# A change to a kernel

A Trainium2 kernel in raw Bass. Each change is traced through the code before it is run; then its result is given, and at the end why.

## The inputs

From the reference program:

~~~python
kernel_name = 'mk_adj_ffn_d1_adj_r2_f9a23a'
~~~

The reference program's inputs, by name, type and shape:

~~~text
x: float32 [64, 128, 128]
adj: int32 [128, 128]
L0_gnn_W: float32 [4, 128, 32]
L0_gnn_a: float32 [4, 64]
L0_ffn_Wr: float32 [128, 8]
L0_ffn_br: float32 [8]
L0_ffn_W1: float32 [8, 128, 256]
L0_ffn_b1: float32 [8, 256]
L0_ffn_W2: float32 [8, 256, 128]
L0_ffn_b2: float32 [8, 128]
L0_ffn_gamma: float32 [128]
L0_ffn_beta: float32 [128]
~~~

## The kernel

This version passes the check below. Parts that the changes do not touch are left out, as marked.

~~~python
from contextlib import ExitStack
import concourse.bass as bass
from concourse import mybir
F32 = mybir.dt.float32
BF16 = mybir.dt.bfloat16
U32 = mybir.dt.uint32
I32 = mybir.dt.int32
ALU = mybir.AluOpType
ACT = mybir.ActivationFunctionType
AX = mybir.AxisListType
P = 128
HEADS, HS = 4, 32
COLS = HS + 2
WHC = HEADS * COLS
PARTS = 3
GRP = 4
EPS = 1e-5
ALPHA = 0.2
MASK = -float(2 ** 53)
R_EI, R_HOT, R_EJ, R_MAX = 0, PARTS, PARTS + PARTS * HEADS, 2 * PARTS + PARTS * HEADS
def gat_moe_kernel(nc, x, adj, gat_w, gat_a, wr, br, w1, b1, w2, b2, gamma, beta,
                   ident_c, select_c, onehot_c, ej_dram, em_dram, id_dram, tw_dram, out):
    NB = x.shape[0]
    E, _, FF = w1.shape
    FC = FF // P
    GROUPS = NB // GRP
    HALF = NB // 2
    HCOLS = HALF * HEADS
    CAP = float(-(-NB * P * 5 // (4 * E)))
    SLOTW = FF + FC
    with ExitStack() as ctx:
        def sb(name, shape, dt=F32):
            return ctx.enter_context(nc.sbuf_tensor(name, shape, dt))
        def sem(name):
            return ctx.enter_context(nc.semaphore(name))
        X = sb("X", [P, NB * P])
        WH = sb("WH", [P, NB * WHC])
        ROWS = sb("ROWS", [P, NB * 512], BF16)
        LX = sb("LX", [P, NB * P], BF16)
        ident = sb("ident", [P, P])
        identb = sb("identb", [P, P], BF16)
        ident4 = sb("ident4", [P, 512], BF16)
        mask4 = sb("mask4", [P, 512], BF16)
        selects = sb("selects", [P, 3 * P], BF16)
        sel_ej, sel_max, sel_b2 = (selects[:, P * n:P * n + P] for n in range(3))
        wx = sb("wx", [P, WHC])
        stats = sb("stats", [P, 2, GRP * 6])
        mv = sb("mv", [P, 2, GRP * 2])
        rstd = sb("rstd", [P, 2, GRP])
        mv2 = sb("mv2", [P, NB * 2])
        rstd2 = sb("rstd2", [P, NB])
        neg_half = sb("neg_half", [P, GRP])
        slot_a = sb("slot_a", [P, 2, 512])
        slot_b = sb("slot_b", [P, 2, 512])
        mx = sb("mx", [P, NB * HEADS])
        parts = sb("parts", [P, 2 * PARTS, P], BF16)
# ... lines 57 to 66 left out
        zs = sb("zs", [P, 2, 512])
        zsum = sb("zsum", [P, NB])
        onehotf, selectf = lre[:, 0, :], lre[:, 1, 0:3 * P]
        abc, wa = dif[:, 0, 0:2 * P], dif[:, 1, 0:2 * P]
        onehot = prb[:, 0, 0:256].bitcast(BF16)
        adji, maskf = hexp[:, 0, 0:P].bitcast(I32), hexp[:, 1, 0:P]
        table_at = 0
        def table(words, rows=NB * 3 // 4):
# ... lines 75 to 93 left out
        ones = sb("ones", [P, P])
        ids = sb("ids", [1, 2 * NB], U32)
        wtok = sb("wtok", [P, 2 * NB])
        PS = ctx.enter_context(nc.psum_tensor("PS", [P, 8, 512], F32))
        ld_x = [sem("ld_x0"), sem("ld_x1")]
        ld_c, ld_adj, ld_w, ld_f = sem("ld_c"), sem("ld_adj"), sem("ld_w"), sem("ld_f")
        setup_done = sem("setup_done")
        zeroed, hot_cast, hot_laid = sem("zeroed"), sem("hot_cast"), sem("hot_laid")
        consts, chain, wx_ready, ones_set = sem("consts"), sem("chain"), sem("wx_ready"), sem("ones_set")
        b1_turned, b1_laid = sem("b1_turned"), sem("b1_laid")
        b2_parts, b2_zero, b2_laid = sem("b2_parts"), sem("b2_zero"), sem("b2_laid")
        a_stats, a_mv, a_rstd = sem("a_stats"), sem("a_mv"), sem("a_rstd")
        a_xn, a_xnT, a_xT, a_wh, a_kept = sem("a_xn"), sem("a_xnT"), sem("a_xT"), sem("a_wh"), sem("a_kept")
        s_parts, s_turned, s_kept = sem("s_parts"), sem("s_turned"), sem("s_kept")
        ej_out, ej_rows, em_out, em_rows = sem("ej_out"), sem("ej_rows"), sem("em_out"), sem("em_rows")
        t_ps, t_mx = sem("t_ps"), sem("t_mx")
        x_ps, x_mp, x_l, x_d, x_p, x_av = (sem(f"x_{n}") for n in ("ps", "mp", "l", "d", "p", "av"))
        x_rec, x_hn, x_hm, x_he, x_el, x_x1 = (sem(f"x_{n}") for n in ("rec", "hn", "hm", "he", "el", "x1"))
        x_st, x_mv, x_kmv, x_keep, x_rs, x_z, x_zt, x_ze, x_zm = (
            sem(f"x_{n}") for n in ("st", "mv", "kmv", "keep", "rs", "z", "zt", "ze", "zm"))
        r_mm, r_sub, r_exp, r_top, r_dram, r_load = (sem(f"r_{n}") for n in ("mm", "sub", "exp", "top", "dram", "load"))
        f_w, f_h, f_g, f_p, f_z, f_r1, f_r, f_st = (
            sem(f"f_{n}") for n in ("w", "h", "g", "p", "z", "r1", "r", "st"))
        f_mv, f_rs, f_y, f_xb, f_o = (sem(f"f_{n}") for n in ("mv", "rs", "y", "xb", "o"))
        stored = [sem("stored0"), sem("stored1")]
        ln_x = X[:, :]
        def wait(eng, s, n):
            if isinstance(n, int) and n <= 0:
                return
            eng.wait_ge(s, n)
        def wait_apart(eng, s, n):
            if not isinstance(n, int):
                eng.reg_alu(counts[eng], n - 1, 1, ALU.add)
                n = counts[eng]
                eng.wait_ge(setup_done, 1)
                eng.wait_ge(setup_done, 1)
            wait(eng, s, n)
        def groups(eng, step, lo, hi, peel, drain):
            for n in range(lo, lo + peel):
                step(n, n % 2)
            with eng.Fori((lo + peel) // 2, hi // 2) as i:
                for q in range(2):
                    step(i * 2 + q, q)
            for n in range(hi, hi + drain):
                step(n, n % 2)
        def due(n, lo=0, hi=GROUPS):
            return not isinstance(n, int) or lo <= n < hi
        def at(n, width, count=1):
            return bass.ds(n * width, width * count)
        def batches(tile, b, count=GRP):
            return tile[:, at(b, P, count)]
# ... lines 145 to 149 left out
        def y_of(q, k, j):
            return PS[:, 4 + 2 * q + k // 2, ((k % 2) * 2 + j) * P:((k % 2) * 2 + j + 1) * P]
        def hid(k):
            return prb[:, k, :] if k < 2 else hexp[:, k - 2, :]
# ... lines 154 to 157 left out
        block = ctx.enter_context(nc.Block())
        @block.sync
        def _(sp):
            for c in range(2):
                b = c * HALF
                sp.dma_start(ln_x[:, b * P:(b + HALF) * P].rearrange("p (b f) -> p b f", f=P),
                             x[b:b + HALF].rearrange("b p f -> p b f")).then_inc(ld_x[c], 16)
                if c == 0:
                    sp.dma_start(wx[:, :].rearrange("p (h c) -> p h c", c=COLS)[:, :, 0:HS],
                                 gat_w.rearrange("h f d -> f h d")).then_inc(ld_w, 16)
                    sp.dma_start(abc[:, :], gat_a.rearrange("h d -> (h d)").partition_broadcast(P)).then_inc(ld_w, 16)
                    sp.dma_start(ident[:, :], ident_c).then_inc(ld_c, 16)
                    sp.dma_start(selectf[:, :], select_c).then_inc(ld_c, 16)
                    sp.dma_start(onehotf[:, :], onehot_c).then_inc(ld_c, 16)
                    sp.dma_start(adji[:, :], adj).then_inc(ld_adj, 16)
            sp.wait_ge(hot_cast, 1)
            sp.wait_ge(zeroed, 2)
            hot = onehot[R_HOT:R_EJ, :].unsqueeze(1).to_broadcast([R_EJ - R_HOT, NB, 512])
            sp.dma_start(ROWS[R_HOT:R_EJ, :].rearrange("p (b c) -> p b c", c=512), hot).then_inc(hot_laid, 16)
            for c in range(2):
                rows = slice(c * HCOLS, (c + 1) * HCOLS)
                sp.wait_ge(s_kept, c + 1)
                sp.dma_start(ej_dram[:, rows, :].rearrange("p r t -> r p t"), partsT[:, 0:PARTS, :]).then_inc(ej_out, 16)
                sp.wait_ge(ej_out, 16 * (c + 1))
                sp.dma_start(ROWS[R_EJ:R_MAX, c * HALF * 512:(c + 1) * HALF * 512],
                             ej_dram[:, rows, :].rearrange("p r t -> p (r t)")).then_inc(ej_rows, 16)
                for p in range(PARTS):
                    r0 = R_HOT + HEADS * p
                    sp.dma_start(LX[r0:r0 + HEADS, c * HALF * P:(c + 1) * HALF * P].rearrange("h (b t) -> h b t", t=P),
                                 ej_dram[p, rows, :].rearrange("(b h) t -> h b t", h=HEADS)).then_inc(ej_rows, 16)
            for c in range(2):
                rows = slice(c * HCOLS, (c + 1) * HCOLS)
                cols = slice(c * HALF * 512, (c + 1) * HALF * 512)
# ... lines 191 to 193 left out
                for k, r0 in ((0, R_EI), (1, R_MAX)):
                    sp.dma_start(ROWS[r0:r0 + PARTS, cols],
                                 em_dram[PARTS * k:PARTS * k + PARTS, rows, :].rearrange("p r t -> p (r t)")
                                 ).then_inc(em_rows, 16)
            sp.wait_ge(x_mp, NB * 3 // 4)
            sp.dma_start(b2f[:, :], b2.rearrange("e d -> (e d)").partition_broadcast(1)).then_inc(ld_f, 16)
            sp.dma_start(b1rows[:, :], b1.rearrange("e (c p) -> (e c) p", p=P)).then_inc(ld_f, 16)
            sp.dma_start(wrt[:, :], wr).then_inc(ld_f, 16)
# ... lines 202 to 226 left out
        def _(pool):
            as3 = lambda v: v.rearrange("p (b f) -> p b f", f=P)
            def inverse_std(n, q, done):
                nc.gpsimd.tensor_scalar(rstd[:, q, :], mv[:, q, 1:2 * GRP:2], EPS, None, ALU.add).then_inc(done, 1)
                wait(pool, done, 2 * n + 1)
                nc.gpsimd.tensor_tensor(rstd[:, q, :], rstd[:, q, :], neg_half[:, :], ALU.pow).then_inc(done, 1)
            def normalise(n, dst, mean, inv, done):
                wide = lambda v: v.unsqueeze(2).to_broadcast([P, GRP, P])
                nc.gpsimd.tensor_tensor(as3(dst), as3(batches(X, n * GRP)), wide(mean), ALU.subtract).then_inc(done, 1)
                wait_apart(pool, done, 2 * n + 1)
                nc.gpsimd.tensor_tensor(as3(dst), as3(dst), wide(inv), ALU.mult).then_inc(done, 1)
            rows32 = ROWS[:, :].bitcast(U32)
            nc.gpsimd.memset(neg_half[:, :], -0.5).then_inc(setup_done, 1)
            pool.wait_ge(setup_done, 1)
            nc.gpsimd.memset(rows32[:, NB * 128:], 0).then_inc(zeroed, 1)
            def a_step(n, q):
                wait_apart(pool, a_mv, GRP * (n + 1))
                inverse_std(n, q, a_rstd)
                wait(pool, a_rstd, 2 * (n + 1))
                wait_apart(pool, a_xnT, n - 1)
                normalise(n, slot_a[:, q, :], mv[:, q, 0:2 * GRP:2], rstd[:, q, :], a_xn)
            groups(pool, a_step, 0, GROUPS, 2, 0)
            def x_step(n, q):
                if due(n - 2):
                    g = n - 2
                    wait_apart(pool, x_el, g + 1)
                    nc.gpsimd.tensor_tensor(batches(X, g * GRP), batches(X, g * GRP), elu[:, q, :],
                                            ALU.add).then_inc(x_x1, 1)
                    wait_apart(pool, x_mv, GRP * (g + 1))
                    inverse_std(g, q, x_rs)
                    wait(pool, x_rs, 2 * (g + 1))
                    wait_apart(pool, x_zt, g - 1)
                    normalise(g, zs[:, q, :], mv[:, q, 0:2 * GRP:2], rstd[:, q, :], x_z)
                    nc.gpsimd.tensor_copy(rstd2[:, at(g, GRP)], rstd[:, q, :]).then_inc(x_keep, 1)
# ... lines 261 to 277 left out
        def _(dve):
            linked = [0]
            def link(ins):
                linked[0] += 1
                ins.then_inc(chain, 1)
                dve.wait_ge(chain, linked[0])
            rows32 = ROWS[:, :].bitcast(U32)
            nc.vector.memset(LX[:, :].bitcast(U32), 0).then_inc(ones_set, 1)
            dve.wait_ge(ones_set, 1)
            nc.vector.memset(LX[0:PARTS, :], 1.0).then_inc(ones_set, 1)
            nc.vector.memset(rows32[:, 0:NB * 128], 0).then_inc(zeroed, 1)
            nc.vector.memset(ones[:, :], 1.0).then_inc(ones_set, 1)
            dve.wait_ge(ld_c, 48)
            nc.vector.tensor_copy(identb[:, :], ident[:, :]).then_inc(consts, 1)
            nc.vector.tensor_copy(ident4[:, :].rearrange("p (r c) -> p r c", c=P),
# ... lines 293 to 307 left out
            def group_stats(n, q, source, done, done_mv, read, used, uses):
                wait(dve, read, GRP * (n - 1))
                for k in range(GRP):
                    nc.vector.bn_stats(stats[:, q, 6 * k:6 * k + 6], source(k)).then_inc(done, 1)
                wait(dve, done, GRP * (n + 1))
                wait_apart(dve, used, uses)
                for k in range(GRP):
                    nc.vector.bn_aggr(mv[:, q, 2 * k:2 * k + 2], stats[:, q, 6 * k:6 * k + 6]).then_inc(done_mv, 1)
            def a_step(n, q):
                if isinstance(n, int) and n == 0:
                    dve.wait_ge(ld_x[0], 16)
                    dve.wait_ge(ld_x[1], 16)
                group_stats(n, q, lambda k: batches(X, n * GRP + k, 1), a_stats, a_mv, a_mv, a_xn, 2 * (n - 1))
            groups(dve, a_step, 0, GROUPS, 2, 0)
            def split(values, first):
                v3 = lambda v: v.rearrange("p (n o) -> p n o", o=1)
                link(nc.vector.tensor_copy(v3(parts[:, first, :]), values))
                link(nc.vector.tensor_tensor(v3(res1[:, :]), values, v3(parts[:, first, :]), ALU.subtract))
                link(nc.vector.tensor_copy(parts[:, first + 1, :], res1[:, :]))
                nc.vector.tensor_tensor(parts[:, first + 2, :], res1[:, :], parts[:, first + 1, :],
                                        ALU.subtract).then_inc(s_parts, 1)
            for c in range(2):
                dve.wait_ge(a_kept, GROUPS * (c + 1))
                if c:
                    dve.wait_ge(s_turned, c)
# ... lines 333 to 337 left out
                nc.vector.tensor_copy(partsT[:, 0:PARTS, :].rearrange("p a b -> p (a b)"),
                                      PS[:, 7, 0:PARTS * P // 2].bitcast(BF16)).then_inc(s_kept, 1)
                link(nc.vector.memset(ej, 1.0))
            def t_step(n, q):
                for k in range(GRP):
                    b = n * GRP + k
                    wait(dve, t_ps, b + 1)
                    nc.vector.tensor_reduce(mx[:, at(b, HEADS)], PS[:, k, :].rearrange("p (h j) -> p h j", j=P),
                                            AX.X, ALU.max).then_inc(t_mx, 1)
            groups(dve, t_step, 0, GROUPS, 2, 0)
            for c in range(2):
                dve.wait_ge(t_mx, NB)
                dve.wait_ge(s_turned, 2 + c)
                s3 = lambda v: v.rearrange("p (n o) -> p n o", o=1)
                mc = mx[:, c * HCOLS:(c + 1) * HCOLS]
# ... lines 353 to 355 left out
                link(nc.vector.scalar_tensor_tensor(lr, top, 1 / ALPHA, top, ALU.mult, ALU.max))
                link(nc.vector.scalar_tensor_tensor(rmax, mc, MASK / 2, lr, ALU.is_ge, ALU.mult))
                link(nc.vector.tensor_scalar(low, mc, MASK / 2, -MASK, ALU.is_lt, ALU.mult))
                link(nc.vector.tensor_tensor(s3(eir), s3(low), ei, ALU.add))
                split(s3(eir), 0)
                dve.wait_ge(s_parts, 2 + 2 * c + 1)
                split(s3(rmax), PARTS)
                dve.wait_ge(s_turned, 2 + c + 1)
                dve.wait_ge(ej_out if c == 0 else em_out, 32 if c == 0 else 16)
                nc.vector.tensor_copy(partsT[:, :, :].rearrange("p a b -> p (a b)"),
                                      PS[:, 7, 0:PARTS * P].bitcast(BF16)).then_inc(s_kept, 1)
            def pair(u, half, g, q):
                bank = 4 + half
                avp = PS[:, bank, 0:2 * HEADS * (HS + 1)].rearrange("p (n c) -> p n c", c=HS + 1)
                wait(dve, x_av, 2 * u + 2)
                if not isinstance(u, int) or u >= 2:
                    wait(dve, x_hn, u - 1)
                nc.vector.reciprocal(rec[:, half, :].rearrange("p (n o) -> p n o", o=1), avp[:, :, HS:HS + 1]).then_inc(x_rec, 1)
                wait(dve, x_rec, u + 1)
                if half == 0:
                    wait(dve, x_el, g - 1)
                nc.vector.tensor_tensor(
                    slot_a[:, q, half * 256:half * 256 + 256].rearrange("p (n d) -> p n d", d=HS), avp[:, :, 0:HS],
                    rec[:, half, :].unsqueeze(2).to_broadcast([P, 2 * HEADS, HS]), ALU.mult).then_inc(x_hn, 1)
            def x_step(n, q):
                for k in range(GRP):
                    b = n * GRP + k
                    if due(n):
                        wait(dve, x_l, b + 1)
                        wait(dve, x_mp, b + 1)
                        wait(dve, x_p, b - 1)
                        nc.vector.tensor_tensor(dif[:, k % 2, :], lre[:, k % 2, :], PS[:, 2 + k % 2, :],
                                                ALU.add).then_inc(x_d, 1)
                    if k == 0 and due(n - 1):
                        pair(2 * n - 2, 0, n - 1, 1 - q)
                    if k == 0 and due(n - 2):
                        g = n - 2
                        wait(dve, x_he, g + 1)
                        wait(dve, x_x1, g - 1)
                        nc.vector.scalar_tensor_tensor(elu[:, q, :], hexp[:, q, :], -1.0, slot_a[:, q, :],
                                                       ALU.add, ALU.max).then_inc(x_el, 1)
                    if k == 1 and due(n - 4):
                        g = n - 4
                        wait(dve, x_ze, g + 1)
                        zt = WH[:, at(g, GRP * WHC)].rearrange("p (b c) -> p b c", c=WHC)[:, :, 0:P]
                        nc.vector.tensor_reduce(zsum[:, at(g, GRP)], zt, AX.X, ALU.add).then_inc(x_zm, 1)
                    if k == 2 and due(n - 1):
                        pair(2 * n - 1, 1, n - 1, 1 - q)
                        wait(dve, x_hn, 2 * n)
                        wait(dve, x_he, n - 2)
                        nc.vector.tensor_scalar(slot_b[:, 1 - q, :], slot_a[:, 1 - q, :], 0.0, None,
                                                ALU.min).then_inc(x_hm, 1)
                    if k == 3 and due(n - 2):
                        g = n - 2
                        wait(dve, x_x1, g + 1)
                        group_stats(g, q, lambda j: batches(X, g * GRP + j, 1), x_st, x_mv, x_mv, x_keep, g - 1)
                        wait(dve, x_mv, GRP * (g + 1))
                        nc.vector.tensor_copy(mv2[:, at(g, 2 * GRP)], mv[:, q, :]).then_inc(x_kmv, 1)
# ... lines 414 to 498 left out
            groups(dve, f_step, 0, GROUPS, 4, 2)
        @block.scalar
        def _(act):
            nc.scalar.preload_act_table(ACT.Exp)
            def a_step(n, q):
                if due(n):
                    wait(act, a_xnT, n + 1)
                    wait(act, a_wh, n - 1)
                    nc.scalar.activation(slot_b[:, q, :], PS[:, q, :], ACT.Identity).then_inc(a_xT, 1)
                if due(n - 1):
                    g, r = n - 1, 1 - q
                    wait(act, a_wh, g + 1)
                    for j in range(2):
                        nc.scalar.activation(WH[:, at(g * 2 + j, 2 * WHC)], PS[:, 2 + 2 * r + j, 0:2 * WHC],
                                             ACT.Identity).then_inc(a_kept, 1)
            groups(act, a_step, 0, GROUPS, 2, 1)
            def x_step(n, q):
                for k in range(GRP):
                    b = n * GRP + k
                    if due(n):
                        wait(act, x_ps, b + 1)
                        wait(act, x_d, b - 1)
                        nc.scalar.activation(lre[:, k % 2, :], PS[:, k % 2, :], ACT.Relu,
                                             scale=1 / ALPHA - 1).then_inc(x_l, 1)
                    if not isinstance(b, int) or 1 <= b <= NB:
                        wait(act, x_d, b)
                        wait(act, x_av, b - 2)
                        nc.scalar.activation(prb[:, (k + 1) % 2, :], dif[:, (k + 1) % 2, :], ACT.Exp,
                                             scale=ALPHA).then_inc(x_p, 1)
                    if k == 3 and due(n - 1):
                        wait(act, x_hm, n)
                        wait(act, x_el, n - 2)
                        nc.scalar.activation(hexp[:, 1 - q, :], slot_b[:, 1 - q, :], ACT.Exp).then_inc(x_he, 1)
                    if k == 3 and due(n - 3):
                        g, r = n - 3, 1 - q
                        wait(act, x_zt, g + 1)
                        zt = WH[:, at(g, GRP * WHC)].rearrange("p (b c) -> p b c", c=WHC)[:, :, 0:P]
                        nc.scalar.activation(zt, PS[:, 6 + r, :].rearrange("p (b f) -> p b f", f=P),
                                             ACT.Identity).then_inc(x_ze, 1)
# ... lines 538 to 567 left out
        def _(pe):
            pe.wait_ge(ld_c, 48)
            pe.wait_ge(wx_ready, 2)
            def a_step(n, q):
                if due(n):
                    wait(pe, a_xn, 2 * (n + 1))
                    wait(pe, a_xT, n - 1)
                    for k in range(GRP):
                        last = nc.tensor.transpose(PS[:, q, k * P:k * P + P], slot_a[:, q, k * P:k * P + P], ident[:, :])
                    last.then_inc(a_xnT, 1)
                if due(n - 1):
                    g, r = n - 1, 1 - q
                    wait(pe, a_xT, g + 1)
                    wait(pe, a_kept, 2 * (g - 1))
                    for k in range(GRP):
                        last = nc.tensor.matmul(PS[:, 2 + 2 * r + k // 2, (k % 2) * WHC:(k % 2 + 1) * WHC],
                                                slot_b[:, r, k * P:k * P + P], wx[:, :], start=True, stop=True)
                    last.then_inc(a_wh, 1)
            groups(pe, a_step, 0, GROUPS, 2, 1)
            def turn(count):
                psb = PS[:, 7, :].bitcast(BF16)
                for p in range(count):
                    last = nc.tensor.transpose(psb[:, p * P:p * P + P], parts[:, p, :], identb[:, :])
                last.then_inc(s_turned, 1)
            pe.wait_ge(consts, 4)
            for c in range(2):
                pe.wait_ge(s_parts, c + 1)
                wait(pe, s_kept, c)
                turn(PARTS)
            pe.wait_ge(hot_laid, 16)
            pe.wait_ge(ej_rows, 16 * 8)
            def t_step(n, q):
                for k in range(GRP):
                    b = n * GRP + k
                    wait(pe, t_mx, b - 3)
                    if isinstance(b, int) and b < GRP:
                        pe.wait_ge(a_kept, 2 * GROUPS)
                    nc.tensor.matmul(PS[:, k, :], identb[:, :], mask4[:, :], start=True, stop=False)
                    nc.tensor.matmul(PS[:, k, :], sel_ej, ROWS[:, at(b, 512)], start=False, stop=True).then_inc(t_ps, 1)
            groups(pe, t_step, 0, GROUPS, 2, 0)
            for c in range(2):
                pe.wait_ge(s_parts, 2 + 2 * (c + 1))
                pe.wait_ge(s_kept, 2 + c)
                turn(2 * PARTS)
            pe.wait_ge(s_kept, 4)
            pe.wait_ge(em_rows, 16 * 4)
            pe.wait_ge(ones_set, 3)
            pe.wait_ge(t_mx, NB)
            def attend(b, k, half, bank):
                wait(pe, x_p, b + 1)
                for h in range(HEADS):
                    o = half * HEADS * (HS + 1) + h * (HS + 1)
                    v = WH[:, bass.ds(b * WHC + h * COLS, HS + 1)]
                    last = nc.tensor.matmul(PS[:, bank, o:o + HS + 1], prb[:, k % 2, h * P:h * P + P], v,
                                            start=True, stop=True)
                last.then_inc(x_av, 1)
            def x_step(n, q):
                for k in range(GRP):
                    b = n * GRP + k
                    if due(n):
                        wait(pe, x_l, b - 1)
                        nc.tensor.matmul(PS[:, k % 2, :], mask4[:, 0:P], ident4[:, :], start=True, stop=False)
                        nc.tensor.matmul(PS[:, k % 2, :], LX[:, at(b, P)], ROWS[:, at(b, 512)],
                                         start=False, stop=True).then_inc(x_ps, 1)
                        wait(pe, x_d, b - 1)
                        nc.tensor.matmul(PS[:, 2 + k % 2, :], mask4[:, 0:P], ident4[:, :], start=True, stop=False)
                        nc.tensor.matmul(PS[:, 2 + k % 2, :], LX[:, at(b, P)], ROWS[:, at(b, 512)], start=False, stop=False)
                        nc.tensor.matmul(PS[:, 2 + k % 2, :], sel_max, ROWS[:, at(b, 512)],
                                         start=False, stop=True).then_inc(x_mp, 1)
                    if not isinstance(b, int) or 2 <= b < NB + 2:
                        if k < 2:
                            if k == 0:
                                wait(pe, x_hn, 2 * n - 2)
                            attend(b - 2, k, k % 2, 5)
                        else:
                            if k == 2:
                                wait(pe, x_hn, 2 * n - 1)
                            attend(b - 2, k, k % 2, 4)
                if due(n - 3):
                    g, r = n - 3, 1 - q
                    wait(pe, x_z, 2 * (g + 1))
                    wait(pe, x_ze, g - 1)
                    for k in range(GRP):
                        last = nc.tensor.transpose(PS[:, 6 + r, k * P:k * P + P], zs[:, r, k * P:k * P + P], ident[:, :])
                    last.then_inc(x_zt, 1)
            groups(pe, x_step, 0, GROUPS, 4, 4)
            pe.wait_ge(x_d, NB)
            pe.wait_ge(ld_f, 16 * (7 + FC))
# ... lines 656 to 659 left out
            nc.tensor.matmul(PS[0:NB, 1, 0:E], ones[0:NB, 0:NB], rt[:, 2, :], start=True, stop=True).then_inc(r_mm, 1)
            pe.wait_ge(r_load, 32)
            pe.wait_ge(b2_laid, 16)
            def f_step(n, q):
                for k in range(GRP):
                    if due(n):
                        b = n * GRP + k
# ... lines 667 to 693 left out
def constants(heads, parts):
    import numpy as np
    select = np.zeros((P, 3 * P), np.float32)
    select[R_EJ:R_EJ + parts, 0:P] = 1
    select[R_MAX:R_MAX + parts, P:2 * P] = -1
    select[0:parts, 2 * P:3 * P] = 1
    onehot = np.zeros((P, heads * P), np.float32)
    for p in range(parts):
        for h in range(heads):
            onehot[R_HOT + heads * p + h, h * P:(h + 1) * P] = 1
    return {"c_ident": np.eye(P, dtype=np.float32), "c_select": select, "c_onehot": onehot}
_INS = ["x", "adj", "L0_gnn_W", "L0_gnn_a", "L0_ffn_Wr", "L0_ffn_br", "L0_ffn_W1", "L0_ffn_b1", "L0_ffn_W2",
        "L0_ffn_b2", "L0_ffn_gamma", "L0_ffn_beta"]
def kernel(**inputs):
# ... lines 708 to 713 left out
    for name in _INS:
        a = _np.ascontiguousarray(inputs[name])
        arrays[f"in_{name}"] = a
        args.append(nc.dram_tensor(f"in_{name}", a.shape, _mybir.dt.from_np(a.dtype), kind="ExternalInput").ap())
    for name, a in constants(HEADS, PARTS).items():
        arrays[name] = a
        args.append(nc.dram_tensor(name, a.shape, _mybir.dt.from_np(a.dtype), kind="ExternalInput").ap())
    nb = inputs["x"].shape[0]
    for name, shape, dt in (("ej_dram", (PARTS, nb * HEADS, P), BF16), ("em_dram", (2 * PARTS, nb * HEADS, P), BF16),
                            ("id_dram", (nb, 2), U32), ("tw_dram", (nb, 2), F32)):
        args.append(nc.dram_tensor(name, shape, dt, kind="Internal").ap())
    args.append(nc.dram_tensor("out_0", (nb, P, P), F32, kind="ExternalOutput").ap())
# ... lines 726 to 729 left out
~~~

## The check

Each version is built for the chip and then run in the instruction-level simulator with its race detector on. The run must end, and the outputs must be finite and agree with the reference within bounds. A version can fail by a data race, a semaphore race, a deadlock, NaN or inf, wrong values, a read of memory that it has not written, or a refusal by the build. The simulator fills memory that was never written with NaN and refuses most reads of bytes that still belong to an earlier tile. The race detector takes semaphore waits and drains, with what follows from them, as order. Queue order serves between TensorE's matmuls and transposes, except in the row-tile case below; on another engine it does not order a compute instruction's write after an earlier compute instruction's read, whatever the distance. It also counts as data races, when nothing orders them, two engines on one PSUM bank and 32-partition quadrant, reads included; two matmuls from different row tiles of one tiling mode into one bank and quadrant; and two Pool instructions in which different Q7 cores both read or both write the same 16 partitions, the cores being counted from each operand's start partition. A wait on an engine's compute instruction covers its earlier compute instructions. Most reads of SBUF or PSUM bytes last written under another tensor's name are refused, padding included.

## Change 1, to the kernel above

~~~diff
--- before.py
+++ after.py
@@ -17,7 +17,7 @@
 EPS = 1e-5
 ALPHA = 0.2
 MASK = -float(2 ** 53)
-R_EI, R_HOT, R_EJ, R_MAX = 0, PARTS, PARTS + PARTS * HEADS, 2 * PARTS + PARTS * HEADS
+R_EJ, R_EI, R_HOT, R_MAX = 0, PARTS, 2 * PARTS, 2 * PARTS + PARTS * HEADS
 def gat_moe_kernel(nc, x, adj, gat_w, gat_a, wr, br, w1, b1, w2, b2, gamma, beta,
                    ident_c, select_c, onehot_c, ej_dram, em_dram, id_dram, tw_dram, out):
     NB = x.shape[0]
@@ -25,9 +25,11 @@
     FC = FF // P
     GROUPS = NB // GRP
     HALF = NB // 2
+    HG = GROUPS // 2
     HCOLS = HALF * HEADS
     CAP = float(-(-NB * P * 5 // (4 * E)))
     SLOTW = FF + FC
+    X_LOADS = ((0, NB // 4), (NB // 4, HALF), (HALF, NB))
     with ExitStack() as ctx:
         def sb(name, shape, dt=F32):
             return ctx.enter_context(nc.sbuf_tensor(name, shape, dt))
@@ -50,6 +52,7 @@
         mv2 = sb("mv2", [P, NB * 2])
         rstd2 = sb("rstd2", [P, NB])
         neg_half = sb("neg_half", [P, GRP])
+        zero = sb("zero", [P, 1])
         slot_a = sb("slot_a", [P, 2, 512])
         slot_b = sb("slot_b", [P, 2, 512])
         mx = sb("mx", [P, NB * HEADS])
@@ -95,15 +98,17 @@
         ids = sb("ids", [1, 2 * NB], U32)
         wtok = sb("wtok", [P, 2 * NB])
         PS = ctx.enter_context(nc.psum_tensor("PS", [P, 8, 512], F32))
-        ld_x = [sem("ld_x0"), sem("ld_x1")]
+        ld_x = [sem(f"ld_x{n}") for n in range(len(X_LOADS))]
         ld_c, ld_adj, ld_w, ld_f = sem("ld_c"), sem("ld_adj"), sem("ld_w"), sem("ld_f")
         setup_done = sem("setup_done")
         zeroed, hot_cast, hot_laid = sem("zeroed"), sem("hot_cast"), sem("hot_laid")
         consts, chain, wx_ready, ones_set = sem("consts"), sem("chain"), sem("wx_ready"), sem("ones_set")
+        lx_zeroed, zero_set = sem("lx_zeroed"), sem("zero_set")
         b1_turned, b1_laid = sem("b1_turned"), sem("b1_laid")
         b2_parts, b2_zero, b2_laid = sem("b2_parts"), sem("b2_zero"), sem("b2_laid")
         a_stats, a_mv, a_rstd = sem("a_stats"), sem("a_mv"), sem("a_rstd")
-        a_xn, a_xnT, a_xT, a_wh, a_kept = sem("a_xn"), sem("a_xnT"), sem("a_xT"), sem("a_wh"), sem("a_kept")
+        a_xn_v, a_xn_p = sem("a_xn_v"), sem("a_xn_p")
+        a_xnT, a_xT, a_wh, a_kept = sem("a_xnT"), sem("a_xT"), sem("a_wh"), sem("a_kept")
         s_parts, s_turned, s_kept = sem("s_parts"), sem("s_turned"), sem("s_kept")
         ej_out, ej_rows, em_out, em_rows = sem("ej_out"), sem("ej_rows"), sem("em_out"), sem("em_rows")
         t_ps, t_mx = sem("t_ps"), sem("t_mx")
@@ -116,7 +121,8 @@
             sem(f"f_{n}") for n in ("w", "h", "g", "p", "z", "r1", "r", "st"))
         f_mv, f_rs, f_y, f_xb, f_o = (sem(f"f_{n}") for n in ("mv", "rs", "y", "xb", "o"))
         stored = [sem("stored0"), sem("stored1")]
-        ln_x = X[:, :]
+        ZSUM = 2 * HEADS * (HS + 1)
+        VB = GRP // 2
         def wait(eng, s, n):
             if isinstance(n, int) and n <= 0:
                 return
@@ -128,9 +134,11 @@
                 eng.wait_ge(setup_done, 1)
                 eng.wait_ge(setup_done, 1)
             wait(eng, s, n)
-        def groups(eng, step, lo, hi, peel, drain):
+        def groups(eng, step, lo, hi, peel, drain, between=None):
             for n in range(lo, lo + peel):
                 step(n, n % 2)
+            if between:
+                between()
             with eng.Fori((lo + peel) // 2, hi // 2) as i:
                 for q in range(2):
                     step(i * 2 + q, q)
@@ -158,28 +166,22 @@
         block = ctx.enter_context(nc.Block())
         @block.sync
         def _(sp):
-            for c in range(2):
-                b = c * HALF
-                sp.dma_start(ln_x[:, b * P:(b + HALF) * P].rearrange("p (b f) -> p b f", f=P),
-                             x[b:b + HALF].rearrange("b p f -> p b f")).then_inc(ld_x[c], 16)
-                if c == 0:
-                    sp.dma_start(wx[:, :].rearrange("p (h c) -> p h c", c=COLS)[:, :, 0:HS],
-                                 gat_w.rearrange("h f d -> f h d")).then_inc(ld_w, 16)
-                    sp.dma_start(abc[:, :], gat_a.rearrange("h d -> (h d)").partition_broadcast(P)).then_inc(ld_w, 16)
-                    sp.dma_start(ident[:, :], ident_c).then_inc(ld_c, 16)
-                    sp.dma_start(selectf[:, :], select_c).then_inc(ld_c, 16)
-                    sp.dma_start(onehotf[:, :], onehot_c).then_inc(ld_c, 16)
-                    sp.dma_start(adji[:, :], adj).then_inc(ld_adj, 16)
+            for c, (b, e) in enumerate(X_LOADS):
+                sp.dma_start(X[:, b * P:e * P].rearrange("p (b f) -> p b f", f=P),
+                             x[b:e].rearrange("b p f -> p b f")).then_inc(ld_x[c], 16)
             sp.wait_ge(hot_cast, 1)
             sp.wait_ge(zeroed, 2)
-            hot = onehot[R_HOT:R_EJ, :].unsqueeze(1).to_broadcast([R_EJ - R_HOT, NB, 512])
-            sp.dma_start(ROWS[R_HOT:R_EJ, :].rearrange("p (b c) -> p b c", c=512), hot).then_inc(hot_laid, 16)
+            hot = onehot[R_HOT:R_MAX, :].unsqueeze(1).to_broadcast([R_MAX - R_HOT, NB, 512])
+            sp.dma_start(ROWS[R_HOT:R_MAX, :].rearrange("p (b c) -> p b c", c=512), hot).then_inc(hot_laid, 16)
+            sp.wait_ge(lx_zeroed, 1)
+            one = onehot[R_EI:R_HOT, 0:P].unsqueeze(1).to_broadcast([PARTS, NB, P])
+            sp.dma_start(LX[R_EI:R_HOT, :].rearrange("p (b c) -> p b c", c=P), one).then_inc(hot_laid, 16)
             for c in range(2):
                 rows = slice(c * HCOLS, (c + 1) * HCOLS)
                 sp.wait_ge(s_kept, c + 1)
                 sp.dma_start(ej_dram[:, rows, :].rearrange("p r t -> r p t"), partsT[:, 0:PARTS, :]).then_inc(ej_out, 16)
                 sp.wait_ge(ej_out, 16 * (c + 1))
-                sp.dma_start(ROWS[R_EJ:R_MAX, c * HALF * 512:(c + 1) * HALF * 512],
+                sp.dma_start(ROWS[R_EJ:R_EI, c * HALF * 512:(c + 1) * HALF * 512],
                              ej_dram[:, rows, :].rearrange("p r t -> p (r t)")).then_inc(ej_rows, 16)
                 for p in range(PARTS):
                     r0 = R_HOT + HEADS * p
@@ -230,21 +232,24 @@
                 nc.gpsimd.tensor_scalar(rstd[:, q, :], mv[:, q, 1:2 * GRP:2], EPS, None, ALU.add).then_inc(done, 1)
                 wait(pool, done, 2 * n + 1)
                 nc.gpsimd.tensor_tensor(rstd[:, q, :], rstd[:, q, :], neg_half[:, :], ALU.pow).then_inc(done, 1)
-            def normalise(n, dst, mean, inv, done):
-                wide = lambda v: v.unsqueeze(2).to_broadcast([P, GRP, P])
-                nc.gpsimd.tensor_tensor(as3(dst), as3(batches(X, n * GRP)), wide(mean), ALU.subtract).then_inc(done, 1)
+            def normalise(n, dst, mean, inv, done, first=0):
+                wide = lambda v: v.unsqueeze(2).to_broadcast([P, GRP - first, P])
+                nc.gpsimd.tensor_tensor(as3(dst), as3(batches(X, n * GRP + first, GRP - first)), wide(mean),
+                                        ALU.subtract).then_inc(done, 1)
                 wait_apart(pool, done, 2 * n + 1)
                 nc.gpsimd.tensor_tensor(as3(dst), as3(dst), wide(inv), ALU.mult).then_inc(done, 1)
             rows32 = ROWS[:, :].bitcast(U32)
             nc.gpsimd.memset(neg_half[:, :], -0.5).then_inc(setup_done, 1)
+            nc.gpsimd.memset(zero[:, :], 0.0).then_inc(zero_set, 1)
             pool.wait_ge(setup_done, 1)
             nc.gpsimd.memset(rows32[:, NB * 128:], 0).then_inc(zeroed, 1)
             def a_step(n, q):
+                wait(pool, a_xn_v, VB * (n - 1))
                 wait_apart(pool, a_mv, GRP * (n + 1))
                 inverse_std(n, q, a_rstd)
                 wait(pool, a_rstd, 2 * (n + 1))
                 wait_apart(pool, a_xnT, n - 1)
-                normalise(n, slot_a[:, q, :], mv[:, q, 0:2 * GRP:2], rstd[:, q, :], a_xn)
+                normalise(n, slot_a[:, q, VB * P:], mv[:, q, 2 * VB:2 * GRP:2], rstd[:, q, VB:], a_xn_p, VB)
             groups(pool, a_step, 0, GROUPS, 2, 0)
             def x_step(n, q):
                 if due(n - 2):
@@ -281,11 +286,7 @@
                 linked[0] += 1
                 ins.then_inc(chain, 1)
                 dve.wait_ge(chain, linked[0])
-            rows32 = ROWS[:, :].bitcast(U32)
-            nc.vector.memset(LX[:, :].bitcast(U32), 0).then_inc(ones_set, 1)
-            dve.wait_ge(ones_set, 1)
-            nc.vector.memset(LX[0:PARTS, :], 1.0).then_inc(ones_set, 1)
-            nc.vector.memset(rows32[:, 0:NB * 128], 0).then_inc(zeroed, 1)
+            nc.vector.memset(LX[:, :].bitcast(U32), 0).then_inc(lx_zeroed, 1)
             nc.vector.memset(ones[:, :], 1.0).then_inc(ones_set, 1)
             dve.wait_ge(ld_c, 48)
             nc.vector.tensor_copy(identb[:, :], ident[:, :]).then_inc(consts, 1)
@@ -314,11 +315,18 @@
                 for k in range(GRP):
                     nc.vector.bn_aggr(mv[:, q, 2 * k:2 * k + 2], stats[:, q, 6 * k:6 * k + 6]).then_inc(done_mv, 1)
             def a_step(n, q):
-                if isinstance(n, int) and n == 0:
-                    dve.wait_ge(ld_x[0], 16)
-                    dve.wait_ge(ld_x[1], 16)
-                group_stats(n, q, lambda k: batches(X, n * GRP + k, 1), a_stats, a_mv, a_mv, a_xn, 2 * (n - 1))
-            groups(dve, a_step, 0, GROUPS, 2, 0)
+                for c, (b, _) in enumerate(X_LOADS):
+                    if isinstance(n, int) and n * GRP == b:
+                        dve.wait_ge(ld_x[c], 16)
+                if due(n):
+                    group_stats(n, q, lambda k: batches(X, n * GRP + k, 1), a_stats, a_mv, a_mv, a_xn_p, 2 * (n - 1))
+                if due(n - 1):
+                    wait(dve, a_xnT, n - 2)
+                    wait_apart(dve, a_rstd, 2 * n)
+                    for k in range(VB):
+                        nc.vector.tensor_scalar(slot_a[:, 1 - q, k * P:k * P + P], batches(X, (n - 1) * GRP + k, 1),
+                                                mv[:, 1 - q, 2 * k:2 * k + 1], rstd[:, 1 - q, k:k + 1], ALU.subtract,
+                                                ALU.mult).then_inc(a_xn_v, 1)
             def split(values, first):
                 v3 = lambda v: v.rearrange("p (n o) -> p n o", o=1)
                 link(nc.vector.tensor_copy(v3(parts[:, first, :]), values))
@@ -326,7 +334,7 @@
                 link(nc.vector.tensor_copy(parts[:, first + 1, :], res1[:, :]))
                 nc.vector.tensor_tensor(parts[:, first + 2, :], res1[:, :], parts[:, first + 1, :],
                                         ALU.subtract).then_inc(s_parts, 1)
-            for c in range(2):
+            def ej_parts(c):
                 dve.wait_ge(a_kept, GROUPS * (c + 1))
                 if c:
                     dve.wait_ge(s_turned, c)
@@ -338,15 +346,17 @@
                 nc.vector.tensor_copy(partsT[:, 0:PARTS, :].rearrange("p a b -> p (a b)"),
                                       PS[:, 7, 0:PARTS * P // 2].bitcast(BF16)).then_inc(s_kept, 1)
                 link(nc.vector.memset(ej, 1.0))
+            groups(dve, a_step, 0, HG, 2, 0)
+            groups(dve, a_step, HG, GROUPS, 4, 1, between=lambda: ej_parts(0))
+            ej_parts(1)
             def t_step(n, q):
                 for k in range(GRP):
                     b = n * GRP + k
                     wait(dve, t_ps, b + 1)
                     nc.vector.tensor_reduce(mx[:, at(b, HEADS)], PS[:, k, :].rearrange("p (h j) -> p h j", j=P),
                                             AX.X, ALU.max).then_inc(t_mx, 1)
-            groups(dve, t_step, 0, GROUPS, 2, 0)
-            for c in range(2):
-                dve.wait_ge(t_mx, NB)
+            def em_parts(c):
+                dve.wait_ge(t_mx, HALF * (c + 1))
                 dve.wait_ge(s_turned, 2 + c)
                 s3 = lambda v: v.rearrange("p (n o) -> p n o", o=1)
                 mc = mx[:, c * HCOLS:(c + 1) * HCOLS]
@@ -356,18 +366,29 @@
                 link(nc.vector.scalar_tensor_tensor(lr, top, 1 / ALPHA, top, ALU.mult, ALU.max))
                 link(nc.vector.scalar_tensor_tensor(rmax, mc, MASK / 2, lr, ALU.is_ge, ALU.mult))
                 link(nc.vector.tensor_scalar(low, mc, MASK / 2, -MASK, ALU.is_lt, ALU.mult))
+                link(nc.vector.scalar_tensor_tensor(rmax, low, 1 / ALPHA - 1, rmax, ALU.mult, ALU.add))
                 link(nc.vector.tensor_tensor(s3(eir), s3(low), ei, ALU.add))
                 split(s3(eir), 0)
                 dve.wait_ge(s_parts, 2 + 2 * c + 1)
                 split(s3(rmax), PARTS)
+            def em_keep(c):
                 dve.wait_ge(s_turned, 2 + c + 1)
                 dve.wait_ge(ej_out if c == 0 else em_out, 32 if c == 0 else 16)
                 nc.vector.tensor_copy(partsT[:, :, :].rearrange("p a b -> p (a b)"),
                                       PS[:, 7, 0:PARTS * P].bitcast(BF16)).then_inc(s_kept, 1)
+            groups(dve, t_step, 0, HG, 2, 0)
+            em_parts(0)
+            groups(dve, t_step, HG, GROUPS, 2, 0, between=lambda: em_keep(0))
+            em_parts(1)
+            em_keep(1)
+            def keep_sums(g):
+                nc.vector.tensor_copy(zsum[:, at(g, GRP)], PS[:, 4, ZSUM:ZSUM + GRP]).then_inc(x_zm, 1)
             def pair(u, half, g, q):
                 bank = 4 + half
                 avp = PS[:, bank, 0:2 * HEADS * (HS + 1)].rearrange("p (n c) -> p n c", c=HS + 1)
                 wait(dve, x_av, 2 * u + 2)
+                if half == 0 and due(g - 3):
+                    keep_sums(g - 3)
                 if not isinstance(u, int) or u >= 2:
                     wait(dve, x_hn, u - 1)
                 nc.vector.reciprocal(rec[:, half, :].rearrange("p (n o) -> p n o", o=1), avp[:, :, HS:HS + 1]).then_inc(x_rec, 1)
@@ -386,19 +407,18 @@
                         wait(dve, x_p, b - 1)
                         nc.vector.tensor_tensor(dif[:, k % 2, :], lre[:, k % 2, :], PS[:, 2 + k % 2, :],
                                                 ALU.add).then_inc(x_d, 1)
+                    if k == 0 and due(n - 4):
+                        wait(dve, x_zt, n - 3)
                     if k == 0 and due(n - 1):
                         pair(2 * n - 2, 0, n - 1, 1 - q)
+                    elif k == 0 and due(n - 4):
+                        keep_sums(n - 4)
                     if k == 0 and due(n - 2):
                         g = n - 2
                         wait(dve, x_he, g + 1)
                         wait(dve, x_x1, g - 1)
                         nc.vector.scalar_tensor_tensor(elu[:, q, :], hexp[:, q, :], -1.0, slot_a[:, q, :],
                                                        ALU.add, ALU.max).then_inc(x_el, 1)
-                    if k == 1 and due(n - 4):
-                        g = n - 4
-                        wait(dve, x_ze, g + 1)
-                        zt = WH[:, at(g, GRP * WHC)].rearrange("p (b c) -> p b c", c=WHC)[:, :, 0:P]
-                        nc.vector.tensor_reduce(zsum[:, at(g, GRP)], zt, AX.X, ALU.add).then_inc(x_zm, 1)
                     if k == 2 and due(n - 1):
                         pair(2 * n - 1, 1, n - 1, 1 - q)
                         wait(dve, x_hn, 2 * n)
@@ -499,7 +519,17 @@
             groups(dve, f_step, 0, GROUPS, 4, 2)
         @block.scalar
         def _(act):
+            act.dma_start(adji[:, :], adj).then_inc(ld_adj, 16)
+            act.dma_start(ident[:, :], ident_c).then_inc(ld_c, 16)
+            act.dma_start(wx[:, :].rearrange("p (h c) -> p h c", c=COLS)[:, :, 0:HS],
+                          gat_w.rearrange("h f d -> f h d")).then_inc(ld_w, 16)
+            act.dma_start(abc[:, :], gat_a.rearrange("h d -> (h d)").partition_broadcast(P)).then_inc(ld_w, 16)
+            act.dma_start(selectf[:, :], select_c).then_inc(ld_c, 16)
+            act.dma_start(onehotf[:, :], onehot_c).then_inc(ld_c, 16)
             nc.scalar.preload_act_table(ACT.Exp)
+            act.wait_ge(zero_set, 1)
+            nc.scalar.activation(ROWS[:, 0:NB * 256].bitcast(F32), zero[:, :].to_broadcast([P, NB * 128]),
+                                 ACT.Identity).then_inc(zeroed, 1)
             def a_step(n, q):
                 if due(n):
                     wait(act, a_xnT, n + 1)
@@ -570,7 +600,8 @@
             pe.wait_ge(wx_ready, 2)
             def a_step(n, q):
                 if due(n):
-                    wait(pe, a_xn, 2 * (n + 1))
+                    wait(pe, a_xn_v, VB * (n + 1))
+                    wait(pe, a_xn_p, 2 * (n + 1))
                     wait(pe, a_xT, n - 1)
                     for k in range(GRP):
                         last = nc.tensor.transpose(PS[:, q, k * P:k * P + P], slot_a[:, q, k * P:k * P + P], ident[:, :])
@@ -583,35 +614,35 @@
                         last = nc.tensor.matmul(PS[:, 2 + 2 * r + k // 2, (k % 2) * WHC:(k % 2 + 1) * WHC],
                                                 slot_b[:, r, k * P:k * P + P], wx[:, :], start=True, stop=True)
                     last.then_inc(a_wh, 1)
-            groups(pe, a_step, 0, GROUPS, 2, 1)
-            def turn(count):
+            def turn(count, parts_due, kept_due):
+                pe.wait_ge(s_parts, parts_due)
+                wait(pe, s_kept, kept_due)
                 psb = PS[:, 7, :].bitcast(BF16)
                 for p in range(count):
                     last = nc.tensor.transpose(psb[:, p * P:p * P + P], parts[:, p, :], identb[:, :])
                 last.then_inc(s_turned, 1)
+            groups(pe, a_step, 0, HG, 2, 0)
             pe.wait_ge(consts, 4)
-            for c in range(2):
-                pe.wait_ge(s_parts, c + 1)
-                wait(pe, s_kept, c)
-                turn(PARTS)
-            pe.wait_ge(hot_laid, 16)
-            pe.wait_ge(ej_rows, 16 * 8)
+            groups(pe, a_step, HG, GROUPS, 4, 1, between=lambda: turn(PARTS, 1, 0))
+            turn(PARTS, 2, 1)
             def t_step(n, q):
+                if isinstance(n, int) and n == 0:
+                    pe.wait_ge(a_kept, 2 * GROUPS)
+                if isinstance(n, int) and n % HG == 0:
+                    pe.wait_ge(ej_rows, 16 * 4 * (n // HG + 1))
                 for k in range(GRP):
                     b = n * GRP + k
                     wait(pe, t_mx, b - 3)
-                    if isinstance(b, int) and b < GRP:
-                        pe.wait_ge(a_kept, 2 * GROUPS)
                     nc.tensor.matmul(PS[:, k, :], identb[:, :], mask4[:, :], start=True, stop=False)
-                    nc.tensor.matmul(PS[:, k, :], sel_ej, ROWS[:, at(b, 512)], start=False, stop=True).then_inc(t_ps, 1)
-            groups(pe, t_step, 0, GROUPS, 2, 0)
-            for c in range(2):
-                pe.wait_ge(s_parts, 2 + 2 * (c + 1))
-                pe.wait_ge(s_kept, 2 + c)
-                turn(2 * PARTS)
+                    nc.tensor.matmul(PS[:, k, :], sel_ej[0:PARTS, :], ROWS[0:PARTS, at(b, 512)],
+                                     start=False, stop=True).then_inc(t_ps, 1)
+            groups(pe, t_step, 0, HG, 2, 0)
+            groups(pe, t_step, HG, GROUPS, 2, 0, between=lambda: turn(2 * PARTS, 4, 2))
+            turn(2 * PARTS, 6, 3)
             pe.wait_ge(s_kept, 4)
-            pe.wait_ge(em_rows, 16 * 4)
-            pe.wait_ge(ones_set, 3)
+            pe.wait_ge(em_rows, 16 * 2)
+            pe.wait_ge(hot_laid, 32)
+            pe.wait_ge(ones_set, 1)
             pe.wait_ge(t_mx, NB)
             def attend(b, k, half, bank):
                 wait(pe, x_p, b + 1)
@@ -621,35 +652,39 @@
                     last = nc.tensor.matmul(PS[:, bank, o:o + HS + 1], prb[:, k % 2, h * P:h * P + P], v,
                                             start=True, stop=True)
                 last.then_inc(x_av, 1)
+            def turn_z(g, r):
+                wait(pe, x_z, 2 * (g + 1))
+                wait(pe, x_ze, g - 1)
+                wait(pe, x_zm, g)
+                for k in range(GRP):
+                    nc.tensor.matmul(PS[:, 4, ZSUM + k:ZSUM + k + 1], zs[:, r, k * P:k * P + P], ones[:, 0:1],
+                                     start=True, stop=True)
+                for k in range(GRP):
+                    last = nc.tensor.transpose(PS[:, 6 + r, k * P:k * P + P], zs[:, r, k * P:k * P + P], ident[:, :])
+                last.then_inc(x_zt, 1)
             def x_step(n, q):
+                if isinstance(n, int) and n == 3:
+                    pe.wait_ge(em_rows, 16 * 4)
                 for k in range(GRP):
                     b = n * GRP + k
                     if due(n):
                         wait(pe, x_l, b - 1)
-                        nc.tensor.matmul(PS[:, k % 2, :], mask4[:, 0:P], ident4[:, :], start=True, stop=False)
                         nc.tensor.matmul(PS[:, k % 2, :], LX[:, at(b, P)], ROWS[:, at(b, 512)],
-                                         start=False, stop=True).then_inc(x_ps, 1)
+                                         start=True, stop=True).then_inc(x_ps, 1)
                         wait(pe, x_d, b - 1)
                         nc.tensor.matmul(PS[:, 2 + k % 2, :], mask4[:, 0:P], ident4[:, :], start=True, stop=False)
                         nc.tensor.matmul(PS[:, 2 + k % 2, :], LX[:, at(b, P)], ROWS[:, at(b, 512)], start=False, stop=False)
                         nc.tensor.matmul(PS[:, 2 + k % 2, :], sel_max, ROWS[:, at(b, 512)],
                                          start=False, stop=True).then_inc(x_mp, 1)
                     if not isinstance(b, int) or 2 <= b < NB + 2:
-                        if k < 2:
-                            if k == 0:
-                                wait(pe, x_hn, 2 * n - 2)
-                            attend(b - 2, k, k % 2, 5)
-                        else:
-                            if k == 2:
-                                wait(pe, x_hn, 2 * n - 1)
-                            attend(b - 2, k, k % 2, 4)
-                if due(n - 3):
-                    g, r = n - 3, 1 - q
-                    wait(pe, x_z, 2 * (g + 1))
-                    wait(pe, x_ze, g - 1)
-                    for k in range(GRP):
-                        last = nc.tensor.transpose(PS[:, 6 + r, k * P:k * P + P], zs[:, r, k * P:k * P + P], ident[:, :])
-                    last.then_inc(x_zt, 1)
+                        if k == 0:
+                            wait(pe, x_hn, 2 * n - 2)
+                        if k == 2:
+                            wait(pe, x_hn, 2 * n - 1)
+                    if k == 2 and due(n - 3):
+                        turn_z(n - 3, 1 - q)
+                    if not isinstance(b, int) or 2 <= b < NB + 2:
+                        attend(b - 2, k, k % 2, 5 if k < 2 else 4)
             groups(pe, x_step, 0, GROUPS, 4, 4)
             pe.wait_ge(x_d, NB)
             pe.wait_ge(ld_f, 16 * (7 + FC))
@@ -660,6 +695,7 @@
             nc.tensor.matmul(PS[0:NB, 1, 0:E], ones[0:NB, 0:NB], rt[:, 2, :], start=True, stop=True).then_inc(r_mm, 1)
             pe.wait_ge(r_load, 32)
             pe.wait_ge(b2_laid, 16)
+            pe.wait_ge(x_ze, GROUPS)
             def f_step(n, q):
                 for k in range(GRP):
                     if due(n):
@@ -698,6 +734,7 @@
     select[R_MAX:R_MAX + parts, P:2 * P] = -1
     select[0:parts, 2 * P:3 * P] = 1
     onehot = np.zeros((P, heads * P), np.float32)
+    onehot[R_EI:R_EI + parts] = 1
     for p in range(parts):
         for h in range(heads):
             onehot[R_HOT + heads * p + h, h * P:(h + 1) * P] = 1
~~~

### Trace

1. Hunks in order.
 - Row constants: R_EJ=0, R_EI=3, R_HOT=6, R_MAX=18 (ROWS, LX, select, onehot).
 - HG, X_LOADS, `zero`, three `ld_x` semaphores, `lx_zeroed`, `zero_set`, `a_xn_v`, `a_xn_p`, ZSUM, VB.
 - `groups` gains `between`.
 - SP: X loaded in three DMAs; the hot rows and the one rows are laid by DMA; constant loads move to ACT.
 - Pool: `zero` memset; `normalise` takes `first`; a_step handles two of four batches.
 - DVE: memsets dropped; a_step normalises two batches; ej and em parts are interleaved with the a and t loops; `low` is folded into `rmax`; zsum comes from PSUM bank 4.
 - ACT: constant loads, zeroing of half of ROWS.
 - PE: split waits, `turn` with its own waits, 3-row t matmul, mask matmul removed from the Relu branch, `turn_z`, an added `x_ze` wait.
 - `constants`: ones at onehot rows R_EI.

2. Sizes. ej_parts and em_parts use `split`, where `values` with HCOLS columns goes into `parts[:, first, :]`, P=128 wide. The DMA `ej_dram[:, rows, :].rearrange("p r t -> r p t")` takes all 128 partitions of `partsT`. So HCOLS = HALF * 4 = 128, giving HALF=32, NB=64, GROUPS=16, HG=8. X_LOADS = ((0,16),(16,32),(32,64)).

3. Rows. ROWS 0..2 hold ej, 3..5 ei, 6..17 onehot, 18..20 max. LX has ones at 3..5 and ej at 6..17, from `LX[r0:r0 + HEADS, ...]` with r0 = 6, 10, 14. The product is ei*1 + ej*onehot, as before. `select[R_EJ:R_EJ + parts, 0:P]` puts sel_ej in rows 0..2, matching `sel_ej[0:PARTS, :]` with `ROWS[0:PARTS, ...]`; both start at partition 0. The source of the ones, `onehot[R_EI:R_HOT, 0:P]`, is row 3..5, set by `onehot[R_EI:R_EI + parts] = 1`. The cast that fills `onehot` is left out.

4. Zeroing. `zeroed` is raised by Pool for the upper half and by ACT for the lower half; SP waits for 2. ACT reads `zero` after `act.wait_ge(zero_set, 1)`. LX is zeroed by DVE, and SP waits `lx_zeroed` before laying the ones. PE waits `hot_laid` 32, the sum of both DMAs, so no partial count arises there.

5. DVE a_step buffers. Can bn_aggr for step n overwrite mv[q] while the DVE tensor_scalar for n-2 still reads it? That tensor_scalar is issued in step n-1, ahead of the bn_stats of step n, and `wait(dve, done, GRP * (n + 1))` waits on those bn_stats, which covers earlier DVE instructions. Pool's read of mv is covered by `a_xn_p` 2(n-1). Pool's write of rstd[q] at n waits `a_xn_v` 2(n-1), the DVE reads of n-2. slot_a[1-q] for n-1 waits `a_xnT` n-2, the transpose of n-3. These buffers hold.

6. X loads, by trips. The old DVE code at n == 0 waited for both loads. The new test is `if isinstance(n, int) and n * GRP == b: dve.wait_ge(ld_x[c], 16)`, with b = 0, 16, 32, i.e. n = 0, 4, 8. The first call is `groups(dve, a_step, 0, HG, 2, 0)`: `range(0, 2)` gives Python integers 0 and 1, then `eng.Fori(1, 4)` yields a runtime i, with n = i*2+q standing for 2..7. The second call, peel 4, gives integers 8, 9, 10, 11, then Fori(6, 8), then integer 16.
 - n=0: waits ld_x[0].
 - n=1: 4 is not in b, no wait.
 - n=2..7: n is not an int, so `isinstance` is false and no wait is emitted.
 - n=8: waits ld_x[2].
 So the `ld_x[1]` wait is emitted for no trip.

7. Does something else order the middle load before its reads? At n=4 DVE issues `bn_stats(..., batches(X, n * GRP + k, 1))` on X batches 16..19, written by the second SP DMA. DVE's other waits up to then are ld_x[0], ld_c 48 and setup waits on other loads and on `chain`, `setup_done`, a_stats, a_mv, a_xn_p, a_xnT and a_rstd. Those a_* counts come from earlier groups, which read only batches 0..15. SP itself waits on no ld_x. Pool's `normalise` for n=4 relies on DVE's mv alone. The ld_x[0] wait does not help: it concerns the earlier DMA, and the Trainium skill's DMA page says that completions on one queue are not FIFO and that only the full 16 means all data landed. The ld_x[2] wait is at n=8, after the reads of n=4..7, and concerns another DMA. Some DVE setup lines are left out, but the printed hunks name every `ld_x` wait belonging to this change, and nothing printed orders these accesses. The SP write and the DVE read of X[:, 2048:4096] stay unordered.

8. Will it be met as NaN or as a race? Each middle or first chunk is 16*128*128*4 = 1 MiB. By the skill's fit, that is a few microseconds. DVE first clears LX and does the constant setup and four groups of statistics, so the data has very likely landed when n=4 runs. Values would then look right, while the missing order remains for the detector, on any schedule.

9. `ej_rows`. Four DMAs for c=0 bring 64, four more for c=1 bring 128, with SP placing no wait on ej_rows between. PE at t n=0 waits for 64. PE's `turn(PARTS, 2, 1)` precedes this wait, so DVE may raise s_kept to 2 and SP may start c=1 while the wait is pending. Increments of c=1 can then help meet 64. The skill's DMA page warns of exactly this for DMAs sharing a semaphore. `em_rows` 32 has the same pattern after `s_kept` 4. Both are later hazards of a semaphore kind.

10. The interleaved turns. PE `turn(PARTS, 1, 0)` sits after integers 8..11, where s_parts 1 depends on DVE ej_parts(0), itself after DVE's step 11 and on `a_kept` 16. ACT's a_kept reaches 16 after group 7, kept at ACT n=8, for which PE's a_wh of group 7 is issued in PE step 8. PE step 11 needs a_xn_v for 11, i.e. VB*12 = 24. DVE normalises group 11 in step 12, after `between`. ej_parts(0) computes its split and then waits s_turned 1 in the left-out lines, or at least before the s_kept copy; PE raises s_turned only in `turn`, after step 11, which needs DVE step 12. Is this a cycle? The printed copy of PS bank 7 into partsT must follow the transpose, yet lines 333 to 337, which hold that wait, are left out, so its placement is not seen.

11. Correction to step 10: DVE's fifth-step lag is real. PE step 11 has `wait(pe, a_xn_v, VB * (n + 1))` = 24, while DVE has raised only 22 by the end of step 11. The copy from PS is in ej_parts itself, so if its unseen wait for s_turned is there, a hang at that point is plausible. It lies after n=4..7 in execution, where the race is already met.

12. Remaining. turn_z columns 264..267 of bank 4 are apart from the 264 attend columns, and keep_sums shares DVE order with `pair`; the `x_zm` wait guards reuse. The removed mask matmul is answered by the `low` term in rmax.

13. Weighing. The middle X load has no wait, certain on every schedule, and its reads come first in execution. The interleaving hang and the ej_rows partial count come later. The forecast is a data race on X between the second load and DVE's bn_stats.

Verdict before the run: it fails with a data race (chance of passing: 4 in 100).

### Result

The version failed with a data race.

~~~text
RaceCondition: Single-core race (core 0)
READ(X) without proper synchronization with prior op WRITE(X) that updates ld_x1 to 16, but this READ only waited on ld_x1 >= 0.
Prior Instruction I-53 :  SP DMACopy out=[dt.float32@X_set+2048:[[8192, 128], [128, 16], [1, 128]]] in=[dt.float32@in_x_set+262144:[[512, 32], [16384, 16], [1, 512]]] queue=qSPDynamicHW mode=Copy oob_is_err=True cce_op=AluOpType.bypass single_packet=False dst_dge_shape=(262144, 4, 512, 16, 1048576, 32, 0, 1) ant_dge_precooked=False  update:S[ld_x1]+=16
Current Instruction I-611 : DVE BNStats out=[dt.float32@stats_set:[[48, 128], [1, 6]]] in=[dt.float32@X_set:R[DVE_tmp_618][[8192, 128], [1, 128]]]  update:S[a_stats]++1
~~~

## Trying a fix

Steps 6 and 7 found it: I-611 reads X with `ld_x1` >= 0 against I-53's 16. A repair can wait before the loop over groups 2 to 7; `between` keeps three loads. Also mended: step 11's hang, step 9's counts, `turn_z(13)` against `pair(30)` on bank 4.

~~~diff
--- before.py
+++ after.py
@@ -182,4 +182,5 @@
                 sp.dma_start(ej_dram[:, rows, :].rearrange("p r t -> r p t"), partsT[:, 0:PARTS, :]).then_inc(ej_out, 16)
                 sp.wait_ge(ej_out, 16 * (c + 1))
+                wait(sp, ej_rows, 16 * 4 * c)
                 sp.dma_start(ROWS[R_EJ:R_EI, c * HALF * 512:(c + 1) * HALF * 512],
                              ej_dram[:, rows, :].rearrange("p r t -> p (r t)")).then_inc(ej_rows, 16)
@@ -194,4 +195,5 @@
                 sp.dma_start(em_dram[:, rows, :].rearrange("p r t -> r p t"), partsT[:, :, :]).then_inc(em_out, 16)
                 sp.wait_ge(em_out, 16 * (c + 1))
+                wait(sp, em_rows, 16 * 2 * c)
                 for k, r0 in ((0, R_EI), (1, R_MAX)):
                     sp.dma_start(ROWS[r0:r0 + PARTS, cols],
@@ -347,5 +349,5 @@
                                       PS[:, 7, 0:PARTS * P // 2].bitcast(BF16)).then_inc(s_kept, 1)
                 link(nc.vector.memset(ej, 1.0))
-            groups(dve, a_step, 0, HG, 2, 0)
+            groups(dve, a_step, 0, HG, 2, 0, between=lambda: dve.wait_ge(ld_x[1], 16))
             groups(dve, a_step, HG, GROUPS, 4, 1, between=lambda: ej_parts(0))
             ej_parts(1)
@@ -624,5 +626,5 @@
             groups(pe, a_step, 0, HG, 2, 0)
             pe.wait_ge(consts, 4)
-            groups(pe, a_step, HG, GROUPS, 4, 1, between=lambda: turn(PARTS, 1, 0))
+            groups(pe, a_step, HG, GROUPS, 2, 1, between=lambda: turn(PARTS, 1, 0))
             turn(PARTS, 2, 1)
             def t_step(n, q):
@@ -680,6 +682,6 @@
                         if k == 0:
                             wait(pe, x_hn, 2 * n - 2)
-                        if k == 2:
-                            wait(pe, x_hn, 2 * n - 1)
+                    if k == 2 and due(n - 1):
+                        wait(pe, x_hn, 2 * n - 1)
                     if k == 2 and due(n - 3):
                         turn_z(n - 3, 1 - q)
~~~

The wait on `ld_x[1]` precedes every read of the middle chunk. PE now turns after group 9, whose `a_xn_v` of 20 DVE reaches before `ej_parts(0)`. SP holds each second set of row loads until the first has counted. At n = 16, `x_hn` 31 is reachable and parts `turn_z` from `pair`. Remaining risk lies in left-out lines: scratch that aliases a live buffer, or a wait on an old `ones_set` count. Chance of passing: 72 in 100.

The patched version passed the check.

The pass confirms that the `ld_x[1]` wait orders the middle load; the patched version was not run on a chip. The fault is cured. Given up: groups 2 and 3, in batches 8 to 15, now wait for a load they do not read. The wait need not come before group 2: with a DVE peel of 6 in that call, the change's own test would emit it at n = 4. No run tested the other hunks alone, and the hang rests on a left-out `s_turned` wait.

## Why change 1 failed

The `isinstance(n, int)` test emits its wait only for steps written out with an integer n, and 4 was not among them. In the original kernel, n == 0 waited for both loads, which protected every later group.

The deciding rule is from the Trainium skill's DMA page: a DMA's data is known to have landed once its full count of 16 has arrived. Before groups 4 to 7, DVE waited for no count that covers the middle load. A chip has no other order here either, so late data would give wrong statistics, though the load has likely landed by then (not run).

The trace in hindsight. The forecast was right, and steps 6 and 7 decided it.

Step 12 is wrong to treat bank 4 as safe: the `x_zm` wait guards the reuse of the four sum columns and covers DVE's earlier reads of the bank, not the reads that follow that `keep_sums`. At PE n = 16, k = 2, `turn_z(13)` waits for x_zm 13, raised by `keep_sums(12)` at the start of `pair(30)`, before that pair's other reads of bank 4. PE had waited only for x_hn 30, and the next x_hn wait is skipped since b = 66. Separate columns do not help: the conflict is per bank and quadrant. The patched version waits there for x_hn 31.

Step 9's doubt is sound in the code: the second set's increments are ordered neither after PE's wait nor after the increments that it counts. The patched version's waits on SP supply the latter. The cycle in steps 10 and 11 (24 needed, 22 raised) rests on a left-out s_turned wait. The "fifth-step lag" of step 11 is a lag of one step: DVE normalises group n - 1 in step n. With PE's peel at 2, PE needs 20 before it turns. No run showed any of these three faults, so the pass does not prove that each hunk was needed.

To carry over. When a load is split and its wait sits under `isinstance(n, int)`, list which trips are peeled integers and check that each load's first batch falls on one of them, or that another wait for that load comes before its first read.
